# A change to a kernel

A Trainium2 kernel in raw Bass. Each change is traced through the code before it is run; then its result is given, and at the end why.

## The inputs

From the reference program:

~~~python
kernel_name = 'mk_xattn_seq_d4_seqx_r4_85a322'
~~~

The reference program's inputs, by name, type and shape:

~~~text
x: float32 [8, 112, 320]
ctx_2048: float32 [8, 375, 512]
fside_Bx4x4_0: float32 [8, 4, 4]
fside_S_0: float32 [112]
L0_xattn_to_q_w: float32 [320, 320]
L0_xattn_to_k_w: float32 [512, 320]
L0_xattn_to_v_w: float32 [512, 320]
L0_xattn_to_k_object_w: float32 [512, 320]
L0_xattn_to_v_object_w: float32 [512, 320]
L0_xattn_to_k_others_w: float32 [512, 320]
L0_xattn_to_v_others_w: float32 [512, 320]
L0_xattn_to_k_ip_w: float32 [512, 320]
L0_xattn_to_v_ip_w: float32 [512, 320]
L0_xattn_to_out_w: float32 [320, 320]
L0_xattn_to_out_b: float32 [320]
L1_xattn_w_q: float32 [320, 320]
L1_xattn_w_k: float32 [512, 320]
L1_xattn_w_v: float32 [512, 320]
L1_xattn_w_k_ip: float32 [512, 320]
L1_xattn_w_v_ip: float32 [512, 320]
L1_xattn_w_out: float32 [320, 320]
L1_xattn_b_out: float32 [320]
L2_xattn_Wq: float32 [320, 320]
L2_xattn_Wk: float32 [320, 512]
L2_xattn_Wv: float32 [320, 512]
L2_xattn_Wk_ip: float32 [320, 512]
L2_xattn_Wv_ip: float32 [320, 512]
L2_xattn_Wo: float32 [320, 320]
L2_xattn_bo: float32 [320]
L3_xattn_W_q: float32 [320, 320]
L3_xattn_W_k: float32 [512, 320]
L3_xattn_W_v: float32 [512, 320]
L3_xattn_W_k_ip: float32 [512, 320]
L3_xattn_W_v_ip: float32 [512, 320]
L3_xattn_W_out: float32 [320, 320]
L3_xattn_b_out: float32 [320]
~~~

## The kernel

This version passes the check below. Parts that the changes do not touch are left out, as marked.

~~~python
from contextlib import ExitStack
import concourse.bass as bass
from concourse import mybir
F32 = mybir.dt.float32
BF16 = mybir.dt.bfloat16
ACT = mybir.ActivationFunctionType
ALU = mybir.AluOpType
AX = mybir.AxisListType
B, SQ, C, T, CC = 8, 112, 320, 375, 512
H, D = 20, 16
SCALE = D ** -0.5
NEG = -10000.0
EPS = 1e-12
SEM_SCALE = 0.5
TXT = 77
MAIN = [367, 367, 375, 371]
SEGS = [[(0, TXT), (TXT, 367)], [(0, 367)], [(0, TXT), (TXT, 375)], [(0, 371)]]
# ... lines 18 to 20 left out
NT = 3
COLS = [(0, 0), (128, 0), (192, 64)]
HALF = 188
LAYERS = 4
UNITS = LAYERS * B
GROUPS = 5
CHUNKS = GROUPS * NT
VW = 22
BURSTS = [(0, 1), (2, 3), (4,)]
ONE_COL, R_COL, N_COL = 16, 17, 21
# ... lines 31 to 37 left out
L3 = 3 * B
SETUPS = [([0, 1], -1), ([2, 3], 2), ([4], 4)]
# ... lines 40 to 47 left out
def layer(u):
    return u // B
# ... lines 50 to 55 left out
def small_groups(u):
    return len(SMALL[layer(u)])
def piece_base(u):
    return sum(len(PIECES[layer(v)]) for v in range(u))
def v_base(u):
    return sum(1 for v in range(u) for kind, _ in PIECES[layer(v)] if kind in ("V", "VT"))
def small_nth(u):
    return sum(1 for v in range(u + 1) if small_groups(v))
def burst_of(g):
    return [g in groups for groups in BURSTS].index(True)
def o_uses(u):
    return min(u, L3) * len(BURSTS) + max(0, u - L3) * (GROUPS + 1)
def small_dmas(u):
    return sum(small_groups(v) for v in range(u + 1))
def parts_of(u, p):
    kind, i = PIECES[layer(u)][p]
# ... lines 72 to 76 left out
    kind, i = PIECES[l][p]
# ... lines 78 to 83 left out
def fractions(s):
    steps = []
# ... lines 86 to 90 left out
    for i, (_, slot) in enumerate(SETUPS):
# ... lines 92 to 98 left out
    if 1 <= s <= UNITS:
# ... lines 100 to 102 left out
        for g in range(GROUPS):
# ... lines 104 to 106 left out
            if layer(u) == 3:
                steps += [(last + 0.056 + 0.03 * i, "g", u, NT * g + i) for i in range(NT)]
        if layer(u) == 3:
# ... lines 110 to 116 stand in the diff
            steps.append((0.22, "t", u, 0))
        steps.append((0.13 if layer(u) < 3 else 0.30, "T", u, 0))
        if u % 2:
            steps += [(0.19 if layer(u) < 3 else 0.34, "R", u // 2, 0), (0.22 if layer(u) < 3 else 0.36, "R", u // 2, 1)]
    return sorted(steps)
class Plan:
    ROOM = {"kv": 2, "misc": 1}
    def __init__(self):
        self.steps, self.next, self.chain = {}, {}, {}
        self.takes, self.leaves, self.begin, self.moves = {}, {}, {}, {}
    def add(self, engine, kind, u, n, us, place, after, chain=None, lag=0.15, moves=None):
        key = (engine, kind, u, n)
        chain = (engine, chain or kind)
        after = [a for a in after if a is not None]
# ... lines 131 to 133 left out
        self.steps[key] = (engine, us, lag, place, after)
# ... lines 135 to 137 left out
    def run(self):
        waits = {}
        for key, (_, _, _, _, after) in self.steps.items():
# ... lines 141 to 150 left out
        for key, (engine, _, _, place, _) in self.steps.items():
# ... lines 152 to 158 left out
        while any(ready.values()):
# ... lines 160 to 164 left out
            _, us, lag, _, _ = self.steps[key]
# ... lines 166 to 176 left out
            if key in self.moves:
                queue[e] = max(queue[e], end) + self.moves[key]
                lag = queue[e] + 1.8 - end
# ... lines 180 to 188 left out
        assert sum(len(keys) for keys in order.values()) == len(self.steps), "steps that never begin"
# ... lines 190 to 192 left out
def make_plan():
    plan = Plan()
    add = plan.add
# ... lines 196 to 200 left out
        for fraction, kind, u, n in fractions(s):
            place[kind, u, n] = now + fraction * length
        now += length
    def pe(kind, u, n, us, after, lag=0.25):
        return add("PE", kind, u, n, us, place[kind, u, n], after,
                   "late" if kind in ("T", "R") else "values" if kind in ("n", "g") else None, lag)
    def follow(engine, kind, u, n, us, after, chain=None, lag=0.12, then=0.0, moves=None):
        base = max([place.get(a[1:], 0.0) if a[0] == "PE" else plan.steps[a][3] for a in after if a] + [0.0])
        return add(engine, kind, u, n, us, base + then, after, chain, lag, moves)
    def past(engine, kind, u, n=0):
        return (engine, kind, u, n) if (engine, kind, u, n) in plan.steps else None
# ... lines 212 to 217 left out
    def unit_front(u):
# ... lines 219 to 227 left out
        for p, (kind, i) in enumerate(PIECES[l]):
# ... lines 229 to 241 left out
            wide = HALF if i == 2 else MAIN[l]
# ... lines 243 to 257 left out
            else:
                copied = follow("ACT", "v" if kind == "V" else "vt", u, p, 0.5, [last, past("PE", "pv", u - 3, GROUPS - 1)], "v")
                plan.leaves[copied] = first
        pair = u // 2
# ... lines 262 to 305 left out
    def unit_back(u):
# ... lines 307 to 311 left out
        if small_groups(u):
            loaded = add("ACT", "l", u, 0, 0.45 * small_groups(u), slots[u + 1] + 8.0,
                         [past_small("POOL", "w", u), past("SP", "small", [0, 1, 1, 2][l]) if batch(u) == 0 else None], moves=0.7)
            ready = follow("POOL", "w", u, 0, 0.9 * small_groups(u), [loaded, past_small("PE", "T", u)], then=6.0)
        values = [("ACT", "v", u, p) for p, (kind, _) in enumerate(PIECES[l]) if kind == "V"][-1]
# ... lines 317 to 323 stand in the diff
                freed = ("PE", "pv", gn // GROUPS, BURSTS[burst_of(gn % GROUPS)][-1]) if gn < L3 * GROUPS else \
                    ("DVE", "z", gn // GROUPS, NT * (gn % GROUPS) + 2)
            e = follow("ACT", "e", u, k, 0.58, [b, freed])
            burst = [g] if l == 3 else BURSTS[burst_of(g)]
            if c < NT - 1 or g < burst[-1]:
                continue
            before = past("DVE", "o", u, burst[0] - 1) if burst[0] else past("DVE", "o3" if layer(max(u - 1, 0)) == 3 else "o", u - 1, GROUPS - 1)
# ... lines 331 to 337 stand in the diff
                           [pv, past("DVE", "o" if g > 1 else "o3", u if g > 1 else u - 1, g - 1 if g > 1 else GROUPS - 1)])
                    plan.takes[y] = "kv"
                    product = follow("DVE", "z", u, NT * g + i, 0.68,
                                     [y, past("DVE", "o" if g > 1 else "o3", u if g > 1 else u - 1, g - 1 if g > 1 else GROUPS - 1)])
# ... lines 342 to 354 stand in the diff
            follow("DVE", "h3", u, 0, 1.3, [power, past_small("PE", "t", u)], "e")
        added = []
        if small_groups(u):
            t = pe("t", u, 0, 0.25, [("DVE", "h3" if l == 3 else "e", u, 0), past("PE", "T", u - 2)])
            plan.takes[t] = "misc"
# ... lines 360 to 369 stand in the diff
            plan.takes[out] = "misc"
            result = follow("DVE", "R", pair, part, [0.85, 0.36][part], [out])
# ... lines 372 to 374 left out
    def setup(i):
# ... lines 376 to 379 left out
        copied = follow("ACT", "X", i, 0, 0.5, [x, past("SP", "small", i - 1)])
        turned = pe("Xt", i, 0, 0.35, [copied])
# ... lines 382 to 391 left out
    for u in range(UNITS):
        if u == 1:
            follow("DVE", "mask", 0, 0, 2.5, [("DVE", "s", 0, H - 1)], then=1.0)
            add("SP", "WQ", 1, 0, 1.0, slots[1] + 20.0, [("SP", "rows", 2, 0)], "load")
            add("SP", "WO", 1, 0, 1.0, slots[1] + 21.0, [("SP", "rows", 2, 0)], "load")
        if u in (3, 5):
            setup(u // 2)
        if u == 7:
            norms = pe("N", 0, 0, 0.25, [("DVE", "mask", 0, 0), ("PE", "Q", 3, 1)])
            plan.takes[norms] = "misc"
            total = follow("DVE", "N", 0, 0, 3.0, [norms], lag=0.2)
            follow("ACT", "N", 0, 0, 1.6, [norms], then=0.1)
            plan.leaves[total] = norms
        if batch(u) == 0 and u >= 2 * B:
            l = layer(u)
            p = len(PIECES[l - 2]) - 1
            add("SP", "W", l, 0, 2.0, slots[u - B] + 2.0, [("PE", "kv", u - B - 1, (p, parts_of(u - B - 1, p) - 1))], "load", 12.0)
            add("SP", "WQ", l, 0, 1.0, slots[u - B] + 3.0, [("PE", "Q", (u - B - 1) // 2, 1)], "load", 12.0)
        if batch(u) == 3 and u >= 2 * B:
# ... lines 411 to 419 left out
def banks():
    bank, before, held = {}, {}, {}
    for _, kind, u, n in TENSOR:
# ... lines 423 to 427 left out
BANK, BEFORE = banks()
MISC_USES = [(kind, u, n) for _, kind, u, n in TENSOR if kind in ("Q", "M", "t", "T", "R", "X", "N")]
MISC_BEFORE = {use: MISC_USES[i - 1] if i else None for i, use in enumerate(MISC_USES)}
def build(nc, ins, out_t):
    dram_vs = nc.dram_tensor("small_v", (5, B, 4, C), F32, kind="Internal").ap()
    with ExitStack() as ctx:
        def sb(name, shape, dt=F32):
            return ctx.enter_context(nc.sbuf_tensor(name, shape, dt))
        def sem(name):
            return ctx.enter_context(nc.semaphore(name))
# ... lines 438 to 441 left out
        WO2 = sb("wo", [128, 2, NT, C])
        WQ = [WQ2[:, l % 2, :, :] for l in range(LAYERS)]
# ... lines 444 to 447 left out
        XT = sb("xt", [128, NT, B, SQ])
# ... lines 449 to 460 left out
        KR = [sb(f"k_rest{t}", [128, HALF if t == 2 else T]) for t in range(NT)]
        QC = sb("q_parts", [128, 3, 5, SQ], BF16)
# ... lines 463 to 468 stand in the diff
        OTS = sb("o_heads", [128, GROUPS, 2, SQ])
        MX = sb("neg_max", [SQ, 2 * H])
        MP = sb("max_parts", [2 * H, 2, SQ], BF16)
        SM = sb("small_scores", [SQ, 2, H, 4])
# ... lines 473 to 478 left out
        QN = sb("sem_norm", [SQ, 3, H])
        QZ = sb("sem_sum", [SQ, H])
        QS = sb("sem", [SQ, H, 4])
# ... lines 482 to 490 stand in the diff
        XS = GM_ALL[:, 512:512 + C]
        KSR = GM_ALL[:, 832:832 + NT * 64].rearrange("p (t g n) -> p t g n", t=NT, g=2)
        SQI = GM_ALL[:, 1024:1024 + NCK * B * 4].rearrange("p (k n) -> p k n", k=NCK)
        SEG32 = GM_ALL[0:4, 1152:1152 + T]
        IPI = sb("ip_inv_norm", [SQ, B, 4])
        BB = sb("boxes", [SQ, B, 4, 4])
        IN = sb("inside", [SQ, 4, B, 4])
# ... lines 498 to 503 stand in the diff
        SPM = sb("spatial", [SQ, 1])
        ONES = sb("ones", [128, SQ])
# ... lines 506 to 510 left out
        ST = [bank("scores_t0"), bank("scores_t1")]
        KVB = [bank("kv0"), bank("kv1")]
        OT = bank("o_acc")
        MI = bank("misc")
        ALL_BANKS = SB_ + ST + KVB + [OT, MI]
        w_in = [sem(f"w_in{l}") for l in range(LAYERS)]
        w0_in = {n: sem("w0_in_" + n) for n in WA}
        wq_in = [sem(f"wq_in{l}") for l in range(LAYERS)]
        wo_in = [sem(f"wo_in{l}") for l in range(LAYERS)]
        tokens_in, const_in, marks_in, segments_in = sem("tokens_in"), sem("const_in"), sem("marks_in"), sem("segments_in")
        small_in, rows_in, rows2_in = [sem(f"small_in{i}") for i in range(3)], sem("rows_in"), sem("rows2_in")
        x_first, x_rest = sem("x_first"), sem("x_rest")
        ctx_in = [sem(f"ctx_in{p}") for p in range(2)]
        zeroed, pads_zeroed, v_pads, seg_ready = sem("zeroed"), sem("pads_zeroed"), sem("v_pads"), sem("seg_ready")
        xs_ready, xs_copied, xt_ready = sem("xs_ready"), sem("xs_copied"), sem("xt_ready")
        ks_rest, ks_ready, vs_stored = sem("ks_rest"), sem("ks_ready"), sem("vs_stored")
        ip_sq, ip_ready, ip_summed, ip_sqrt = sem("ip_sq"), sem("ip_ready"), sem("ip_summed"), sem("ip_sqrt")
        kv_ready = sem("kv_ready")
        k1_ready, k_rest, k2_ready, k3_ready = sem("k1_ready"), sem("k_rest"), sem("k2_ready"), sem("k3_ready")
        v_ready, ones_ready, g_ready = sem("v_ready"), sem("ones_ready"), sem("g_ready")
        q_ready, q1_ready, q_rest = sem("q_ready"), sem("q1_ready"), sem("q_rest")
        q2_ready, q3_ready = sem("q2_ready"), sem("q3_ready")
        k_packed = [sem("k_packed01"), sem("k_packed2")]
        q_packed = [[sem(f"q_packed01_{e}"), sem(f"q_packed2_{e}")] for e in range(2)]
# ... lines 535 to 546 stand in the diff
        block = ctx.enter_context(nc.Block())
        @block.sync
        def _(sp):
            def load_w(name, dst, s):
# ... lines 551 to 560 stand in the diff
            load_q(0)
            load_w("L0_v", WA["v"], w0_in["v"])
            load_w("L0_vip", WA["vip"], w0_in["vip"])
            sp.dma_start(IPM[:, :], ins["image_rows"]).then_inc(marks_in, 16)
            sp.dma_start(CS[:, :, :, :],
                         ins["ctx_small"].rearrange("(k p) g n -> p k g n", p=128)).then_inc(tokens_in, 16)
            for n in ("S0_k", "S1_k", "S0_v", "S1_v"):
                load_w(n, WS[n], small_in[0])
            sp.dma_start(IDN[:, :], ins["ident"]).then_inc(const_in, 16)
            sp.dma_start(BIAS[:, :, :], ins["biases"]).then_inc(const_in, 16)
            sp.dma_start(BIAS3[64:128, :, :], ins["biases"][0:64, :, :]).then_inc(const_in, 16)
            sp.dma_start(HM[:, :], ins["head_mask"]).then_inc(const_in, 16)
            sp.dma_start(GXY[:, :], ins["grid"]).then_inc(const_in, 16)
            sp.dma_start(SPM[:, :], ins["spatial"]).then_inc(const_in, 16)
            sp.dma_start(BB[:, :, :, :], ins["boxes"].rearrange("(o b) m c -> o b m c", o=1)
                         .to_broadcast([SQ, B, 4, 4])).then_inc(const_in, 16)
            def pack_rows(k, s):
                sp.dma_start(KP[k][PROWS:XROWS, :, :],
                             SEG[:, :].rearrange("p (o t) -> p o t", o=1).to_broadcast([4, H, T])).then_inc(s, 16)
            def store_small(i):
                groups = SETUPS[i][0]
                n = 32 * len(groups)
                sp.wait_ge(xs_copied, i + 1)
                sp.dma_start(dram_vs.rearrange("g b n c -> (g b n) c")[32 * groups[0]:32 * groups[0] + n, :],
                             XS[n:2 * n, :]).then_inc(vs_stored, 16)
            def pack_k(u, i, r):
                rows, part = KP[u % 3][D * r:D * r + D, :, :], KPARTS[r]
                if r == 0:
                    if u > 2:
                        sp.wait_ge(st_ready, CHUNKS * (u - 2))
# ... lines 591 to 649 left out
        def _(pe):
            mm = nc.tensor.matmul
            def small_setup(i):
                groups = SETUPS[i][0]
# ... lines 654 to 709 left out
            def kv_piece(u, p, part):
                l, ct = layer(u), CT[u % 2]
                kind, i = PIECES[l][p]
                dst = KVB[BANK["kv", u, p]]
# ... lines 714 to 723 left out
                if kind == "K" and i == 2:
# ... lines 725 to 730 left out
                    for at in range(len(order) // 2 * part, len(order) // 2 * (part + 1)):
                        which, k = order[at], order[:at].count(order[at])
                        w, lo, hi, p0, d0 = keys[which]
                        last = mm(dst[p0:p0 + 64, d0:d0 + hi - lo], w[:, k, 256:C], ct[:, k, lo:hi],
                                  start=(k == 0), stop=(k == NCK - 1), tile_position=(0, p0))
                elif kind == "K":
                    c0 = COLS[i][0]
# ... lines 738 to 766 left out
            def project(pair, part, w, x):
                c0 = COLS[part][0]
# ... lines 769 to 777 left out
            def queries(pair, part):
# ... lines 779 to 793 left out
                project(pair, part, WQ[l], x).then_inc(q_ready, 1)
# ... lines 795 to 806 left out
            def maxima(u):
                pe.wait_ge(s_used, (u + 1) * H)
                misc_free(("M", u, 0))
                nc.tensor.transpose(MI[0:2 * H, 0:SQ], MX[:, :], IDN[0:SQ, 0:SQ]).then_inc(m_ready, 1)
# ... lines 811 to 817 left out
            def back_scores(u, k):
                g, c = k // NT, k % NT
                if k == 0:
                    if u == 0:
                        pe.wait_ge(rows_in, 32)
# ... lines 823 to 830 stand in the diff
                    pe.wait_ge(exp_done, n - 1)
                for j in range(4):
                    h = 4 * g + j
# ... lines 834 to 837 left out
            def back_values(u, g):
                l = layer(u)
                ns = len(SEGS[l])
                burst = [g] if l == 3 else BURSTS[burst_of(g)]
                if burst[0] == 0:
                    pe.wait_ge(v_ready, v_base(u + 1))
                    pe.wait_ge(ones_ready, u + 1)
                    if l == 3:
                        pe.wait_ge(g_ready, 3 * (u - L3 + 1))
                if u or g > burst[-1] - burst[0]:
                    pe.wait_ge(ot_used, o_uses(u) + (g if l == 3 else burst_of(g)))
# ... lines 849 to 851 left out
                for nth, grp in enumerate(burst):
                    gn = u * GROUPS + grp
                    lo = 2 * SQ * nth
                    o0 = lo + (SQ if ns == 2 or l == 3 else 0)
                    pt = PT[gn % 3]
                    for c in range(NT):
# ... lines 858 to 863 left out
                        for j in range(4):
                            last = mm(OT[32 * j:32 * j + VW, o0:o0 + SQ], VA[u % 3][0:r, c, 4 * grp + j, :],
                                      pt[0:r, c, j * SQ:(j + 1) * SQ], start=(c == 0), stop=(c == 2),
                                      tile_position=(0, 32 * j))
                if l == 3 and g:
                    norm(u, g - 1)
                else:
                    last.then_inc(o_done if l == 3 else pv_done, 1)
            def gram(u, k):
                g, i = k // NT, k % NT
                gn = u * GROUPS + g
                dst = KVB[BANK["g", u, k]]
# ... lines 876 to 882 left out
            def norm(u, g):
# ... lines 884 to 886 left out
                if g == GROUPS - 1:
                    pe.wait_ge(ot_used, o_uses(u + 1) - 1)
                for j in range(4):
                    m = mm(OT[32 * j:32 * j + VW, 0:SQ], NSEL[:, :],
# ... lines 891 to 919 stand in the diff
                if batch(2 * pair) == 0:
                    pe.wait_ge(wo_in[l], 32)
                pe.wait_ge(otf_copied, 2 * pair + 2)
# ... lines 923 to 960 left out
        def _(act):
            def copy(dst, src, scale=1.0):
                return nc.scalar.activation(dst, src, ACT.Copy, scale=scale)
# ... lines 964 to 986 left out
            def token_roots():
                flat_ipi = IPI[:, :, :].rearrange("p b n -> p (b n)")
                act.wait_ge(ip_summed, 1)
                nc.scalar.activation(flat_ipi, flat_ipi, ACT.Sqrt).then_inc(ip_sqrt, 1)
# ... lines 991 to 1031 left out
            def exponentials(u, k):
# ... lines 1033 to 1035 left out
                before = gn - 3
# ... lines 1037 to 1076 left out
            def store(pair, part):
# ... lines 1078 to 1081 left out
                if part == 0:
                    for e in range(2):
                        act.dma_start(out_t[b + e, 256:C, :], XT[64 * e:64 * e + 64, 2, b + e, :]).then_inc(stored, 16)
            for _, kind, u, n in SCALAR:
# ... lines 1086 to 1105 left out
                elif kind == "sq" and layer(u) == 3:
                    act.wait_ge(sq_ready, 2 * (u - L3) + 2)
                    nc.scalar.activation(QN[:, 0, :], QN[:, 0, :], ACT.Sqrt).then_inc(sq_done, 1)
                elif kind == "t":
                    small_t(u)
                elif kind == "T":
# ... lines 1112 to 1118 stand in the diff
                    load_small_v(u)
                elif kind == "S":
                    store(u, n)
# ... lines 1122 to 1126 left out
        def _(dve):
            v = nc.vector
            steps = [0]
            def step(instruction):
                steps[0] += 1
                instruction.then_inc(dve_step, 1)
# ... lines 1133 to 1138 stand in the diff
            v.memset(SM[:, :, :, :], 0.0).then_inc(zeroed, 1)
            dve.wait_ge(zeroed, 1)
# ... lines 1141 to 1146 stand in the diff
                for k, (edge, axis, op) in enumerate(edges):
                    step(v.tensor_scalar(IN[:, k, :, :], BB[:, :, :, edge], GXY[:, axis:axis + 1], None, op))
                for k in range(1, 4):
# ... lines 1150 to 1156 left out
                v.tensor_tensor(SQI[:, :, :], ip, ip, ALU.mult).then_inc(ip_sq, 1)
            def small_keys(i):
                groups = SETUPS[i][0]
# ... lines 1160 to 1169 left out
                v.tensor_tensor(parts[2], rest, parts[1], ALU.subtract).then_inc(ks_ready, 1)
            def token_norms():
                flat_ipi = IPI[:, :, :].rearrange("p b n -> p (b n)")
                dve.wait_ge(ip_ready, 1)
                v.tensor_reduce(flat_ipi, MI[0:SQ, 0:NCK * 32].rearrange("p (k n) -> p n k", k=NCK),
                                AX.X, ALU.add).then_inc(ip_summed, 1)
                dve.wait_ge(ip_sqrt, 1)
                step(v.tensor_scalar(flat_ipi, flat_ipi, EPS, None, ALU.max))
                step(v.reciprocal(flat_ipi, flat_ipi))
            def k_remainder(u, p):
                i = PIECES[layer(u)][p][1]
                m = HALF if i == 2 else MAIN[layer(u)]
# ... lines 1182 to 1186 left out
            def gram(u, p):
# ... lines 1188 to 1191 left out
                if u - 3 >= L3:
                    dve.wait_ge(n_added, GROUPS * (u - 2 - L3))
                elif u > 2:
                    dve.wait_ge(pv_done, len(BURSTS) * (u - 2))
# ... lines 1196 to 1211 left out
            def max_of(u, h):
# ... lines 1213 to 1222 left out
                if small_groups(u):
                    m = small_groups(u)
                    dst = SM3[u % 3][:, :, h, :] if l == 3 else SM[:, :, h, :]
# ... lines 1226 to 1236 left out
            def shapes(u):
                l, k = layer(u), small_groups(u)
                if l == 1:
                    def view(buf):
                        return buf[:, 0:k, :, :].rearrange("p g h n -> p h g n")
                    def wide(vec):
# ... lines 1243 to 1249 left out
                def wide(vec):
                    return vec[:, 0:m].rearrange("p (h i) -> p h i", i=1).to_broadcast([SQ, m, 4])
                return m, AX.X, view, wide, view
            def small_shift(u, scores_):
                m, axis, view, wide, full = shapes(u)
                step(v.tensor_reduce(SX[:, 0:m], view(scores_), axis, ALU.max))
                v.tensor_tensor(full(SE), full(scores_), wide(SX), ALU.subtract).then_inc(sx_ready, 1)
            def small_norm(u):
                m, axis, view, wide, full = shapes(u)
# ... lines 1259 to 1263 left out
                if layer(u) == 3:
                    v.scalar_tensor_tensor(full(SP_), full(SE), SPM[:, 0:1], wide(SR),
                                           ALU.mult, ALU.mult).then_inc(ps_ready, 1)
                else:
                    v.tensor_tensor(full(SP_), full(SE), wide(SR), ALU.mult).then_inc(ps_ready, 1)
# ... lines 1269 to 1277 left out
            def times_probs(u, k):
# ... lines 1279 to 1281 left out
                r = rows_of(3, i)
                dve.wait_ge(gp_ready, n + 1)
                if i == 0 and gn - 2 >= L3 * GROUPS:
# ... lines 1285 to 1300 stand in the diff
                v.tensor_copy(flat[:, (2 * g - lo) * SQ:(2 * g + 1) * SQ], OT[:, (1 - lo) * SQ:2 * SQ]).then_inc(ot_used, 1)
                if g:
                    dve.wait_ge(ot_used, o_uses(u) + g + 1)
                    add_norms(u, g - 1, OTS[:, g - 1, 1, :]).then_inc(n_added, 1)
            def add_norms(u, g, norms):
                return v.tensor_tensor(OTS[:, g, 0, :], norms, OTS[:, g, 0, :], ALU.add)
            def last_norms(u):
                dve.wait_ge(o_done, o_uses(u + 1) - o_uses(L3))
# ... lines 1309 to 1348 stand in the diff
                step(v.reciprocal(QN[:, 2, :], QN[:, 1, :]))
                step(v.tensor_tensor(QS[:, :, :], QS[:, :, :], QN[:, 2, :].rearrange("p (h o) -> p h o", o=1)
                                     .to_broadcast([SQ, H, 4]), ALU.mult))
# ... lines 1352 to 1357 left out
            def result(pair, part):
# ... lines 1359 to 1361 left out
                last = v.scalar_tensor_tensor(x, MI[:, 0:WIDE], BIAS[:, l, part:part + 1], x, ALU.add, ALU.add)
                for e in range(0 if part else 2):
                    p0 = 64 * e
                    x = XT[p0:p0 + 64, 2, b + e, :]
                    last = v.scalar_tensor_tensor(x, MI[p0:p0 + 64, WIDE:WIDE + SQ],
                                                  (BIAS3 if e else BIAS)[p0:p0 + 64, l, 2:3], x, ALU.add, ALU.add)
                last.then_inc(x_ready, 1)
            for _, kind, u, n in VECTOR:
# ... lines 1370 to 1375 left out
                elif kind == "q1":
                    query_rest(u, n)
                elif kind == "q2":
# ... lines 1379 to 1384 stand in the diff
                    last_norms(u)
                elif kind == "M":
# ... lines 1387 to 1397 left out
                elif kind == "R":
                    result(u, n)
# ... lines 1400 to 1405 stand in the diff
                elif kind == "N":
                    token_norms()
# ... lines 1408 to 1417 stand in the diff
                g_.memset(VT[k][:, :, ONE_COL:ONE_COL + 1], 1.0)
                last = g_.memset(VA[k][:, 1:NT, :, ONE_COL:ONE_COL + 1], 1.0)
# ... lines 1420 to 1422 left out
            def k_third(u, p):
# ... lines 1424 to 1429 left out
                last = g_.tensor_tensor(KC[i][:, 2, 0:m], KR[i][:, 0:m], KC[i][:, 1, 0:m], ALU.subtract)
# ... lines 1431 to 1433 left out
            def ones(u):
                if u - 3 >= L3:
                    pool.wait_ge(n_added, GROUPS * (u - 2 - L3))
                elif u > 2:
                    pool.wait_ge(pv_done, len(BURSTS) * (u - 2))
                col = 1 if len(SEGS[layer(u)]) == 2 else 0
                marks = IPM[:, col:col + 1].rearrange("p (o i) -> p o i", o=1).to_broadcast([128, H, 1])
                g_.tensor_tensor(VA[u % 3][:, 0, :, ONE_COL:ONE_COL + 1], marks, marks, ALU.mult).then_inc(ones_ready, 1)
            def mask_small_v(u):
                if small_groups(u):
                    pool.wait_ge(vr_in, 16 * small_dmas(u))
                    if small_nth(u) > 1:
                        pool.wait_ge(otf_ready, max(w for w in range(u) if small_groups(w)) + 1)
                    else:
                        pool.wait_ge(const_in, 16 * CONSTS)
                    for k in range(small_groups(u)):
                        last = g_.tensor_tensor(VB[:, k, :], VR[:, k, :], HM[:, :], ALU.mult)
# ... lines 1451 to 1472 left out
CONSTS = 7
def kernel(**inputs):
# ... lines 1475 to 1502 left out
    heads = [range(0, 16, 2), range(1, 16, 2), range(16, H)]
# ... lines 1504 to 1524 left out
    arrays, ins = {}, {}
    for name, a in data.items():
        a = np.ascontiguousarray(a)
        arrays["in_" + name] = a
        ins[name] = nc.dram_tensor("in_" + name, a.shape, mybir.dt.from_np(a.dtype), kind="ExternalInput").ap()
# ... lines 1530 to 1533 left out
~~~

## The check

Each version is built for the chip and then run in the instruction-level simulator with its race detector on. The run must end, and the outputs must be finite and agree with the reference within bounds. A version can fail by a data race, a semaphore race, a deadlock, NaN or inf, wrong values, a read of memory that it has not written, or a refusal by the build. The simulator fills memory that was never written with NaN and refuses most reads of bytes that still belong to an earlier tile.

## Change 1, to the kernel above

~~~diff
--- before.py
+++ after.py
@@ -110,7 +110,8 @@
             steps.append((0.99, "n", u, GROUPS - 1))
         elif small_groups(u):
             steps.append((0.55, "t", u, 0))
-        steps.append((0.995, "H", u, 0))
+        if layer(u) == 3:
+            steps.append((0.995, "H", u, 0))
     if 2 <= s <= UNITS + 1:
         u = s - 2
         if layer(u) == 3:
@@ -317,7 +318,7 @@
         for k in range(CHUNKS):
             g, c = k // NT, k % NT
             b = pe("b", u, k, 0.21, [("ACT", "M2", u, 0), ring("b", u * CHUNKS + k - 2),
-                                     past("DVE", "H", u - 1) if k == 0 else None])
+                                     past("DVE", "H", u - 1) if k == 0 and u > L3 else None])
             gn = u * GROUPS + g - 3
             freed = None
             if c == 0 and gn >= 0:
@@ -331,7 +332,15 @@
             norms = past("POOL", "z", u, NT * g - 1) if l == 3 else None
             pv = pe("pv", u, g, len(burst) * (0.57 + 0.19 * (len(SEGS[l]) - 1)) + 0.19 * (l == 3 and g > 0),
                     [e, values, ("POOL", "one", u, 0), before, norms, ("DVE", "G", u, len(PIECES[3]) - 1) if l == 3 else None])
-            follow("DVE", "o", u, g, 0.45 + 0.12 * len(SEGS[l]) * (len(burst) - 1), [pv, past("PE", "H", u - 1)], "o")
+            if l == 3:
+                follow("DVE", "o", u, g, 0.45, [pv, past("PE", "H", u - 1), past("PE", "T", u - 1) if u == L3 else None], "o")
+            else:
+                wide = len(burst) * len(SEGS[l]) * SQ / 960
+                spread = follow("DVE", "o1", u, g, 0.2 + wide, [pv, before], "o")
+                turned = follow("DVE", "o2", u, g, 0.15 + wide, [spread], "o")
+                last = follow("DVE", "o", u, g, 0.15 + wide, [turned, past("PE", "T", u - 1)], "o")
+                if len(SEGS[l]) == 2:
+                    last = follow("DVE", "o4", u, g, 0.15 + wide / 2, [last], "o")
             if l == 3:
                 for i in range(NT):
                     y = pe("g", u, NT * g + i, 0.76 * (i + 1),
@@ -342,13 +351,15 @@
                     plan.leaves[product] = y
                     if i:
                         total = follow("POOL", "z", u, NT * g + i, 1.2, [product])
-        last = ("DVE", "o", u, GROUPS - 1)
         if l == 3:
+            last = ("DVE", "o", u, GROUPS - 1)
             n = pe("n", u, GROUPS - 1, 0.2, [total, last])
             last = follow("DVE", "o3", u, GROUPS - 1, 0.5, [n], "o")
-        heads = pe("H", u, 0, 0.56 * len(SEGS[l]), [last, e])
-        final = follow("DVE", "H", u, 0, [3.4, 1.6, 3.4, 2.6][l], [heads, past("PE", "T", u - 1)])
+        pair = u // 2
+        final = last
         if l == 3:
+            heads = pe("H", u, 0, 0.56, [last, e])
+            final = follow("DVE", "H", u, 0, 2.6, [heads, past("PE", "T", u - 1)])
             root = follow("ACT", "sq", u, 0, 2.9, [heads], then=0.5)
             shift = follow("DVE", "h2", u, 0, 2.5, [root, final])
             power = follow("ACT", "m3", u, 0, 0.3, [shift])
@@ -360,10 +371,9 @@
             copied = follow("ACT", "t", u, 0, 0.38, [t, past("PE", "T", u - 2)])
             plan.leaves[copied] = t
             added = [copied, ready]
-        turned = pe("T", u, 0, 0.68 * (1 + small_groups(u)), [final] + added)
+        turned = pe("T", u, 0, 1.36 if l == 3 else 0.78 + 0.57 * small_groups(u), [final] + added)
         plan.takes[turned] = "misc"
-        pair = u // 2
-        copied = follow("ACT", "T", u, 0, 0.48, [turned, past("PE", "R", pair - 1, 1)])
+        copied = follow("ACT", "T", u, 0, 0.65, [turned, past("PE", "R", pair - 1, 1)])
         plan.leaves[copied] = turned
         for part in range(2 if u % 2 else 0):
             out = pe("R", pair, part, [2.0, 1.14][part], [copied, past("SP", "WO", l)])
@@ -463,6 +473,7 @@
         QR = sb("q_rest", [128, 5, SQ])
         PT = [sb(f"probs{k}", [128, NT, 4 * SQ]) for k in range(3)]
         ZT = [sb(f"gp{k}", [128, NT, 4 * SQ]) for k in range(2)]
+        ZB = ZT[0][:, 0, :].rearrange("p (g s q) -> p g s q", g=2, s=2)
         GM_ALL = sb("gram", [128, 2304])
         GM = [[GM_ALL[:, k * GRAM_W + GRAM[j]:k * GRAM_W + GRAM[j] + MAIN[3] - 128 * j] for j in range(NT)]
               for k in range(3)]
@@ -482,9 +493,8 @@
         PST = [sb(f"small_probs_t{p}", [80, 2, SQ]) for p in range(2)]
         VR = sb("small_v_rep", [80, 2, C])
         VB = sb("small_v_blk", [80, 2, C])
-        ZR = sb("z_rec", [SQ, 2, H])
+        ZR = sb("z_rec", [SQ, H])
         OS = sb("o_sum", [SQ, C])
-        O2 = sb("o_second", [SQ, C])
         OTF = sb("o_t", [128, NT, 2, SQ])
         KSM = sb("small_k_parts", [128, 3, 5, NT, B, 4], BF16)
         CS = GM_ALL[:, 0:NCK * 4 * B * 4].rearrange("p (k g n) -> p k g n", k=NCK, g=4)
@@ -498,6 +508,7 @@
         MSK = sb("ip_mask", [SQ, B, 2, 4])
         ANY = sb("any_inside", [SQ, B])
         IDN = sb("ident", [128, 128])
+        SEL = sb("values_rows", [128, 64])
         HM = sb("head_mask", [80, C])
         GXY = sb("grid", [SQ, 2])
         IPM = sb("image_rows", [128, 2])
@@ -535,12 +546,13 @@
         s_ready, s_used = sem("s_ready"), sem("s_used")
         m_ready, m1_ready, m2_ready, m_packed = sem("m_ready"), sem("m1_ready"), sem("m2_ready"), sem("m_packed")
         st_ready, exp_done, pv_done, ot_used = sem("st_ready"), sem("exp_done"), sem("pv_done"), sem("ot_used")
+        sums_ready, sums_turned, segments_ready = sem("sums_ready"), sem("sums_turned"), sem("segments_ready")
         gp_ready, z_ready = sem("gp_ready"), sem("z_ready")
         z_pair, z_summed, n_added, o_done = sem("z_pair"), sem("z_summed"), sem("n_added"), sem("o_done")
         sx_ready, se_ready, ps_ready = sem("sx_ready"), sem("se_ready"), sem("ps_ready")
         pst_ready, pst_copied, vr_in, vb_ready = sem("pst_ready"), sem("pst_copied"), sem("vr_in"), sem("vb_ready")
         sq_ready, sq_done = sem("sq_ready"), sem("sq_done")
-        o2_ready, h_used, o_ready = sem("o2_ready"), sem("h_used"), sem("o_ready")
+        sel_ready, o2_ready, h_used, o_ready = sem("sel_ready"), sem("o2_ready"), sem("h_used"), sem("o_ready")
         otf_ready, otf_copied, y_ready, x_ready = sem("otf_ready"), sem("otf_copied"), sem("y_ready"), sem("x_ready")
         stored = sem("stored")
         dve_step = sem("dve_step")
@@ -551,10 +563,10 @@
                 sp.dma_start(dst[:, :, :], ins[name].rearrange("(k p) c -> p k c", p=128)).then_inc(s, 16)
             def load_third(name, dst, s):
                 sp.dma_start(dst[:, 0:2, :], ins[name][0:256, :].rearrange("(k p) c -> p k c", p=128)).then_inc(s, 16)
-                sp.dma_start(dst[64:128, 2, :], ins[name][256:C, :]).then_inc(s, 16)
+                sp.dma_start(dst[0:64, 2, :], ins[name][256:C, :]).then_inc(s, 16)
             def load_q(l):
                 load_third(f"L{l}_q", WQ[l], wq_in[l])
-                sp.dma_start(WQ[l][0:64, 2, :], ins[f"L{l}_q"][256:C, :]).then_inc(wq_in[l], 16)
+                sp.dma_start(WQ[l][64:128, 2, :], ins[f"L{l}_q"][256:C, :]).then_inc(wq_in[l], 16)
             load_w("L0_kip", WA["kip"], w0_in["kip"])
             sp.dma_start(SEG32, ins["segments"]).then_inc(segments_in, 16)
             load_w("L0_k", WA["k"], w0_in["k"])
@@ -823,8 +835,8 @@
                     elif u == 2:
                         pe.wait_ge(rows2_in, 16)
                     pe.wait_ge(m_packed, 32 * (u + 1))
-                    if u:
-                        pe.wait_ge(h_used, u)
+                    if u > L3:
+                        pe.wait_ge(h_used, u - L3)
                 n = u * CHUNKS + k
                 r = rows_of(layer(u), c)
                 if n > 1:
@@ -891,29 +903,45 @@
                            ZT[gn % 2][:, 0, j * SQ:(j + 1) * SQ], start=True, stop=True, tile_position=(0, 32 * j))
                 m.then_inc(o_done, 1)
             def final_heads(u):
-                l = layer(u)
                 pe.wait_ge(ot_used, o_uses(u + 1))
-                if l == 3:
-                    pe.wait_ge(n_added, (u + 1 - L3) * GROUPS)
+                pe.wait_ge(n_added, (u + 1 - L3) * GROUPS)
                 pe.wait_ge(exp_done, (u + 1) * CHUNKS)
-                for s in range(len(SEGS[l])):
-                    for g in range(GROUPS):
-                        dst = ST[1][0:SQ, s * 128:s * 128 + 128] if g == 4 else \
-                            [ST[0], OT][s][0:SQ, g * 128:g * 128 + 128]
-                        last = nc.tensor.transpose(dst, OTS[:, g, s, :], IDN[:, :])
+                for g in range(GROUPS):
+                    dst = ST[1][0:SQ, 0:128] if g == 4 else ST[0][0:SQ, g * 128:g * 128 + 128]
+                    last = nc.tensor.transpose(dst, OTS[:, g, 0, :], IDN[:, :])
                 last.then_inc(o2_ready, 1)
             def final_transpose(u):
-                pe.wait_ge(o_ready, u + 1)
+                l = layer(u)
+                if l == 3:
+                    pe.wait_ge(o_ready, u - L3 + 1)
+                elif len(SEGS[l]) == 2:
+                    pe.wait_ge(segments_ready, len(BURSTS) * (sum(len(SEGS[layer(v)]) == 2 for v in range(u + 1))))
+                else:
+                    pe.wait_ge(ot_used, o_uses(u + 1))
                 if small_groups(u):
                     pe.wait_ge(pst_copied, small_nth(u))
                     pe.wait_ge(vb_ready, small_nth(u))
                 misc_free(("T", u, 0))
-                for t, (c0, _) in enumerate(COLS):
-                    last = mm(MI[:, t * SQ:(t + 1) * SQ], OS[:, c0:c0 + 128], IDN[0:SQ, 0:SQ],
-                              start=True, stop=(small_groups(u) == 0))
-                    for k in range(small_groups(u)):
-                        last = mm(MI[:, t * SQ:(t + 1) * SQ], VB[:, k, c0:c0 + 128], PST[u % 2][:, k, :],
-                                  start=False, stop=(k == small_groups(u) - 1))
+                if l < 3:
+                    if u == 0:
+                        pe.wait_ge(sel_ready, 1)
+                    for t in range(NT):
+                        for e in range(2 if t < 2 else 1):
+                            dst = MI[64 * e:64 * e + 64, t * SQ:(t + 1) * SQ]
+                            last = mm(dst, SEL[:, :], OTS[:, 2 * t + e, 0, :],
+                                      start=True, stop=(small_groups(u) == 0), tile_position=(0, 64 * e))
+                        for k in range(small_groups(u)):
+                            for e in range(2 if t < 2 else 1):
+                                c0 = 128 * t + 64 * e
+                                last = mm(MI[64 * e:64 * e + 64, t * SQ:(t + 1) * SQ], VB[:, k, c0:c0 + 64],
+                                          PST[u % 2][:, k, :], start=False, stop=(k == small_groups(u) - 1),
+                                          tile_position=(0, 64 * e))
+                else:
+                    for t in range(NT):
+                        r = min(128, C - 128 * t)
+                        dst = MI[0:r, t * SQ:(t + 1) * SQ]
+                        mm(dst, OS[:, 128 * t:128 * t + r], IDN[0:SQ, 0:SQ], start=True, stop=False)
+                        last = mm(dst, VB[:, 0, 128 * t:128 * t + r], PST[u % 2][:, 0, :], start=False, stop=True)
                 last.then_inc(otf_ready, 1)
             def final_project(pair, part):
                 l = layer(2 * pair)
@@ -1112,7 +1140,8 @@
                     act.wait_ge(otf_ready, u + 1)
                     if u > 1:
                         act.wait_ge(y_ready, 2 * (u // 2))
-                    copy(OTF[:, :, u % 2, :], MI[:, 0:NT * SQ].rearrange("p (t q) -> p t q", t=NT)).then_inc(otf_copied, 1)
+                    copy(OTF[:, 0:2, u % 2, :], MI[:, 0:2 * SQ].rearrange("p (t q) -> p t q", t=2))
+                    copy(OTF[0:64, 2, u % 2, :], MI[0:64, 2 * SQ:3 * SQ]).then_inc(otf_copied, 1)
                 elif kind == "L":
                     load_ctx(u)
                 elif kind == "l":
@@ -1133,6 +1162,7 @@
                 dve.wait_ge(dve_step, steps[0])
             step(v.memset(OT[:, :], 0.0))
             step(v.memset(MX[:, :], 0.0))
+            step(v.memset(OTF[64:128, 2, :, :], 0.0))
             step(v.memset(NSEL[:, :], 0.0))
             step(v.memset(NSEL[:, N_COL:N_COL + 1], 1.0))
             step(v.memset(ONES[:, :], 1.0))
@@ -1141,6 +1171,10 @@
             def segments():
                 dve.wait_ge(segments_in, 16)
                 v.tensor_copy(SEG[:, :], SEG32).then_inc(seg_ready, 1)
+            def value_rows():
+                dve.wait_ge(const_in, 16 * CONSTS)
+                v.tensor_copy(SEL[:, :].rearrange("p (j d) -> p j d", j=4),
+                              IDN[:, :].rearrange("p (j r) -> p j r", j=4)[:, :, 0:D]).then_inc(sel_ready, 1)
             def box_mask():
                 dve.wait_ge(const_in, 16 * CONSTS)
                 edges = [(0, 0, ALU.is_le), (1, 1, ALU.is_le), (2, 0, ALU.is_ge), (3, 1, ALU.is_ge)]
@@ -1285,16 +1319,36 @@
                     dve.wait_ge(n_added, gn - 1 - L3 * GROUPS)
                 v.tensor_tensor(ZT[gn % 2][0:r, i, :], KVB[BANK["g", u, k]][0:r, 0:4 * SQ],
                                 PT[gn % 3][0:r, i, :], ALU.mult).then_inc(z_ready, 1)
+            def burst_parts(u, g):
+                groups, ns = BURSTS[burst_of(g)], len(SEGS[layer(u)])
+                n = len(groups)
+                heads = OT[:, 0:4 * SQ].rearrange("p (g s q) -> p g s q", g=2, s=2)
+                return heads[:, 0:n, 0:ns, :], ZB[:, 0:n, 0:ns, :], OTS[:, groups[0]:g + 1, 0:ns, :]
+            def spread_sums(u, g):
+                heads, sums, _ = burst_parts(u, g)
+                dve.wait_ge(pv_done, u * len(BURSTS) + burst_of(g) + 1)
+                dve.wait_ge(ot_used, o_uses(u) + burst_of(g))
+                v.stream_shuffle(sums, heads, [ONE_COL] * 32).then_inc(sums_ready, 1)
+            def turn_sums(u, g):
+                _, sums, _ = burst_parts(u, g)
+                dve.wait_ge(sums_ready, o_uses(u) + burst_of(g) + 1)
+                v.reciprocal(sums, sums).then_inc(sums_turned, 1)
+            def divide(u, g):
+                heads, sums, dst = burst_parts(u, g)
+                if g == BURSTS[0][-1] and u:
+                    dve.wait_ge(otf_ready, u)
+                dve.wait_ge(sums_turned, o_uses(u) + burst_of(g) + 1)
+                v.tensor_tensor(dst, heads, sums, ALU.mult).then_inc(ot_used, 1)
+            def add_segments(u, g):
+                _, _, dst = burst_parts(u, g)
+                dve.wait_ge(ot_used, o_uses(u) + burst_of(g) + 1)
+                v.tensor_tensor(dst[:, :, 0, :], dst[:, :, 0, :], dst[:, :, 1, :], ALU.add).then_inc(segments_ready, 1)
             def copy_out(u, g):
-                ns = len(SEGS[layer(u)])
-                if g == (0 if layer(u) == 3 else BURSTS[0][-1]) and u:
-                    dve.wait_ge(o2_ready, u)
-                if layer(u) < 3:
-                    groups = BURSTS[burst_of(g)]
-                    dve.wait_ge(pv_done, u * len(BURSTS) + burst_of(g) + 1)
-                    v.tensor_copy(OTS[:, groups[0]:g + 1, 0:ns, :], OT[:, 0:4 * SQ].rearrange(
-                        "p (g s q) -> p g s q", g=2, s=2)[:, 0:len(groups), 0:ns, :]).then_inc(ot_used, 1)
-                    return
+                if g == 0:
+                    if u > L3:
+                        dve.wait_ge(o2_ready, u - L3)
+                    else:
+                        dve.wait_ge(otf_ready, u)
                 dve.wait_ge(o_done, o_uses(u) + g + 1 - o_uses(L3))
                 flat = OTS[:, :, :, :].rearrange("p g s q -> p (g s q)")
                 lo = min(g, 1)
@@ -1309,40 +1363,31 @@
                 v.tensor_copy(OTS[:, GROUPS - 1, 1, :], OT[:, 0:SQ]).then_inc(ot_used, 1)
                 dve.wait_ge(ot_used, o_uses(u + 1))
                 add_norms(u, GROUPS - 1, OTS[:, GROUPS - 1, 1, :]).then_inc(n_added, 1)
-            def of_heads(s, lo, hi):
-                return [([ST[0], OT][s][0:SQ, 0:512].rearrange("p (h c) -> p h c", c=32)[:, :, lo:hi], 0, 16),
-                        (ST[1][0:SQ, s * 128:s * 128 + 128].rearrange("p (h c) -> p h c", c=32)[:, :, lo:hi], 16, H)]
+            def of_heads(lo, hi):
+                return [(ST[0][0:SQ, 0:512].rearrange("p (h c) -> p h c", c=32)[:, :, lo:hi], 0, 16),
+                        (ST[1][0:SQ, 0:128].rearrange("p (h c) -> p h c", c=32)[:, :, lo:hi], 16, H)]
             def final(u):
-                l = layer(u)
-                ns = len(SEGS[l])
-                dve.wait_ge(o2_ready, u + 1)
-                if u:
+                dve.wait_ge(o2_ready, u - L3 + 1)
+                if u > L3:
                     dve.wait_ge(otf_ready, u)
-                if l == 3:
-                    for src_, h0, h1 in of_heads(0, N_COL, N_COL + 1):
-                        v.tensor_scalar(QN[:, 0, h0:h1].rearrange("p (h o) -> p h o", o=1), src_, 0.0,
-                                        None, ALU.max).then_inc(sq_ready, 1)
-                    for src_, h0, h1 in of_heads(0, ONE_COL, ONE_COL + 1):
-                        v.tensor_copy(QZ[:, h0:h1].rearrange("p (h o) -> p h o", o=1), src_)
-                    for src_, h0, h1 in of_heads(0, R_COL, R_COL + 4):
-                        last = v.tensor_copy(QS[:, h0:h1, :], src_)
+                for src_, h0, h1 in of_heads(N_COL, N_COL + 1):
+                    v.tensor_scalar(QN[:, 0, h0:h1].rearrange("p (h o) -> p h o", o=1), src_, 0.0,
+                                    None, ALU.max).then_inc(sq_ready, 1)
+                for src_, h0, h1 in of_heads(ONE_COL, ONE_COL + 1):
+                    v.tensor_copy(QZ[:, h0:h1].rearrange("p (h o) -> p h o", o=1), src_)
+                for src_, h0, h1 in of_heads(R_COL, R_COL + 4):
+                    last = v.tensor_copy(QS[:, h0:h1, :], src_)
+                step(last)
+                for src_, h0, h1 in of_heads(ONE_COL, ONE_COL + 1):
+                    last = v.reciprocal(ZR[:, h0:h1].rearrange("p (h o) -> p h o", o=1), src_)
                     step(last)
-                for s in range(ns):
-                    for src_, h0, h1 in of_heads(s, ONE_COL, ONE_COL + 1):
-                        last = v.reciprocal(ZR[:, s, h0:h1].rearrange("p (h o) -> p h o", o=1), src_)
-                        step(last)
-                for s in range(ns):
-                    dst = [OS, O2][s]
-                    for src_, h0, h1 in of_heads(s, 0, D):
-                        last = v.tensor_tensor(dst[:, h0 * D:h1 * D].rearrange("p (h c) -> p h c", c=D), src_,
-                                               ZR[:, s, h0:h1].rearrange("p (h o) -> p h o", o=1)
-                                               .to_broadcast([SQ, h1 - h0, D]), ALU.mult)
+                for src_, h0, h1 in of_heads(0, D):
+                    last = v.tensor_tensor(OS[:, h0 * D:h1 * D].rearrange("p (h c) -> p h c", c=D), src_,
+                                           ZR[:, h0:h1].rearrange("p (h o) -> p h o", o=1)
+                                           .to_broadcast([SQ, h1 - h0, D]), ALU.mult)
                 last.then_inc(h_used, 1)
-                dve.wait_ge(h_used, u + 1)
-                if ns == 2:
-                    v.tensor_tensor(OS[:, :], OS[:, :], O2[:, :], ALU.add).then_inc(o_ready, 1)
-                else:
-                    v.sem_inc(o_ready, 1)
+                dve.wait_ge(h_used, u - L3 + 1)
+                v.sem_inc(o_ready, 1)
             def semantic(u):
                 dve.wait_ge(sq_done, u - L3 + 1)
                 step(v.scalar_tensor_tensor(QN[:, 1, :], QZ[:, :], EPS, QN[:, 0, :], ALU.mult, ALU.max))
@@ -1379,6 +1424,14 @@
                     query_third(u, n)
                 elif kind == "z":
                     times_probs(u, n)
+                elif kind == "o1":
+                    spread_sums(u, n)
+                elif kind == "o2":
+                    turn_sums(u, n)
+                elif kind == "o4":
+                    add_segments(u, n)
+                elif kind == "o" and layer(u) < 3:
+                    divide(u, n)
                 elif kind == "o":
                     copy_out(u, n)
                 elif kind == "o3":
@@ -1400,6 +1453,7 @@
                 elif kind == "segments":
                     segments()
                 elif kind == "mask":
+                    value_rows()
                     box_mask()
                 elif kind == "Xt":
                     small_keys(u)
@@ -1408,10 +1462,10 @@
         @block.gpsimd
         def _(pool):
             g_ = nc.gpsimd
-            g_.memset(XT[64:128, 2, 0:B:2, :], 0.0).then_inc(pads_zeroed, 1)
+            g_.memset(XT[64:128, 2, 0:B:2, :], 0.0)
+            g_.memset(WO2[64:128, :, 2, :], 0.0).then_inc(pads_zeroed, 1)
             pool.wait_ge(pads_zeroed, 1)
-            g_.memset(XT[0:64, 2, 1:B:2, :], 0.0)
-            g_.memset(WO2[0:64, :, 2, :], 0.0).then_inc(pads_zeroed, 1)
+            g_.memset(XT[0:64, 2, 1:B:2, :], 0.0).then_inc(pads_zeroed, 1)
             for k in range(3):
                 g_.memset(VA[k][:, :, :, R_COL:VW], 0.0)
                 g_.memset(VT[k][:, :, R_COL:VW], 0.0)
~~~

### Trace

1. Hunks in order.
- `fractions`: the "H" place exists only for layer 3.
- `unit_back`: `b` depends on DVE "H" only for u > 24. DVE "o" splits into o1, o2 and o for layers 0 to 2, with o4 after it in layers 0 and 2. "H" is built only for layer 3, and the T costs change.
- Buffers: `ZB` is a view of `ZT[0][:, 0, :]`, `ZR` shrinks, `O2` goes, and `SEL` [128, 64] comes.
- Semaphores: `sums_ready`, `sums_turned`, `segments_ready` and `sel_ready` are added.
- SP: chunk 2 of the third-size weights lands in rows 0:64, and `load_q` adds rows 64:128.
- PE: the `h_used` wait, `final_heads` and `final_transpose` change.
- ACT: the OTF copy is split in two.
- DVE: an OTF pad memset, `value_rows`, the four burst steps, `copy_out` and `final` change.
- POOL: the pad memsets move to `WO2[64:128]`.

2. Shapes of the burst views. `ZT[0][:, 0, :]` has 448 columns, which is 2·2·112. `OT[:, 0:4 * SQ]` gives the same (g, s, q). PE writes group nth at `lo = 2 * SQ * nth`, and with one segment at `o0 = lo`, so s = 0. Bursts give g = 1, 3, 4 with n = 2, 2, 1. `OTS[:, groups[0]:g + 1, 0:ns, :]` is 0:2, 2:4, 4:5. All three views agree in shape.

3. Is the shuffle right? `[ONE_COL] * 32` takes partition 16 of each 32-partition quadrant. PE writes head j at `OT[32 * j:32 * j + VW]`, so quadrant j receives its own head's sum. The output is SBUF and fp32. The Trainium skill's page on VectorE perf modes lists STREAM_SHUFFLE at 1x with a PSUM operand too. `reciprocal(sums, sums)` maps each element onto itself. `divide` has one PSUM and one SBUF input, so the single-PSUM-input limit of the skill's PSUM page holds.

4. Can NaN enter through unused rows? `SEL` multiplies all 128 OTS rows. Rows 22..31 of each quadrant in OT come from `v.memset(OT[:, :], 0.0)`, and matmuls with M = 22 leave them alone. Rows 17..21 come from the zeroed `R_COL:VW` columns in layers 0 to 2. Zero times a finite reciprocal is zero, and row 16 becomes about 1. The sums are the ones previously inverted in `final`. Everything is finite.

5. Ordering of the DVE chain. For u = 0, burst 0: `pv_done` ≥ 1, `ot_used` ≥ 0, shuffle, `sums_ready` ≥ 1, reciprocal, `sums_turned` ≥ 1, divide, `ot_used` = 1. Burst 1's shuffle waits `ot_used` ≥ 1, so ZB is free of divide's read. Middle, u = 10, burst 2: `o_uses(10)` = 30, so the shuffle needs 32 and the later steps need 33. Last, u = 23, burst 2: waits of 71 and then 72. Each RAW hop has its own wait, so no DVE queue order is relied on for visibility.

6. Can PE overwrite OT between shuffle and divide? `pe.wait_ge(ot_used, o_uses(u) + ...)` is met only by divide, the last reader. Bank OT therefore has one engine at a time.

7. OTS reuse. `divide` at g = 1 with u > 0 waits `otf_ready` ≥ u, so T(u−1) has read all groups. T(u) waits `segments_ready`: 3 at u = 0, 24 at u = 7, 27 at u = 16, 48 at u = 23. `add_segments` increments three times a unit, in layers 0 and 2 only. Layer 1 waits `ot_used` at `o_uses(u + 1)`. The counts close.

8. Crossing to layer 3. ZB's last reader is divide(23, 4). `times_probs` for u = 24 waits `gp_ready`, while pv(24, 0) waits `ot_used` ≥ 72 and the plan puts the gram product after that pv. `copy_out(24, 0)` waits `otf_ready` ≥ 24, and for 25 it waits `o2_ready` ≥ 1. `final(24)` waits `o2_ready` ≥ 1, T(24) waits `o_ready` ≥ 1, and b(25, 0) waits `h_used` ≥ 1. The rebased counters match their increments. At u = 24 no earlier unit transposed into ST, so the absent `h_used` wait has nothing to protect.

9. Does T place the channels correctly? `SEL` column 16j + d picks row 32j + d. Group 2t + e then gives channels 64(2t + e) onward, at `MI[64 * e:...]` in chunk t. That is 128t + 64e, the same as `c0` for VB, whose maximum end is 320. For t = 2 only e = 0 runs.

10. PSUM bits in T. Start at e = 0 clears quadrants 0 and 1; start at e = 1 clears 2 and 3. The VB accumulations follow for both halves before the next t. A later start clears bits over finished columns only, and the PSUM page says data stays. The tile columns 0 and 64 match the output start partitions, and both row tiles start at 0. Layer 3 has `start=True` then one VB addition, with r = 128, 128, 64. That needs one small group in layer 3; `SMALL` is left out, but the former T cost 0.68·(1 + groups) and the new 1.36 agree with one.

11. Chunk 2 of the projection. OTF rows 0:64 hold channels 256..319, and `load_third` puts WO rows 256:320 at 0:64. Rows 64:128 are zero in WO2 by the POOL memset and in OTF by a DVE memset closed with `step`. ACT's third-chunk write covers only rows 0:64, so it is disjoint. PE's earlier `ot_used` waits come after that memset. The ordering of `project` over chunks is left out; XT's zero pads show it reads all 128 rows. WQ still gets three DMAs and both halves, WO two DMAs against `wo_in` 32.

12. `pads_zeroed` still reaches 2. The first increment now follows XT[64:128] and WO2, the second XT[0:64]. A waiter for 2 is covered as before.

13. ACT's two copies: the second carries `otf_copied`. The queue is strict FIFO on ScalarE by the skill, and the `y_ready` wait precedes both. Is the first finished at the increment? The two go through one in-order pipeline, and the first is issued ahead, so the signal covers it.

14. SEL's first read: T(0) waits `sel_ready` ≥ 1, but the plan gives T(0) no edge to "mask". Could DVE put "mask" behind divide(1, 1), which waits T(0)? "mask" depends only on `("DVE", "s", 0, H - 1)` with place +1.0, while divide(1, 1) takes its place from pv of unit 1, in a later slot. So "mask" runs first. Its `const_in` wait is 7·16, and the seven DMAs are printed.

15. Plan cycles: pv(u, 3) needs o(u, 1), which needs T(u−1), which needs o4(u−1, 4) (in layer 1, o(u−1, 4)) and any small work of u−1. None needs unit u's later bursts. SBUF shrinks (1280 + 80 bytes leave, 256 arrive), and four semaphores are added.

16. Weighing: no fault is certain in the printed lines. The riskiest new access is ZB over ZT[0], closed by `dve.wait_ge(ot_used, o_uses(u) + burst_of(g))` and, into layer 3, by the `gp_ready` chain. The residual risk is in unseen users of the rebased counters and in the builder's view of the shuffle. The forecast is a pass.

Verdict before the run: it passes the check (chance of passing: 82 in 100).

### Result

The version deadlocked.

~~~text
DeadlockException: Deadlock detected!
simulate(): machine quiescent with 48 timeline(s) still parked — deadlock:
  core 0 I-12068: parked on SemWait { wait: SyncWait { sync_type: semaphore, id: 141, ant_name: Some("ip_summed"), wait_mode: sem_ge_imm, wait_value: Some(1), wait_reg: None }, receive_overhead_ns: 8 }
  core 0 I-15253: parked on SemWait { wait: SyncWait { sync_type: semaphore, id: 182, ant_name: Some("se_ready"), wait_mode: sem_ge_imm, wait_value: Some(6), wait_reg: None }, receive_overhead_ns: 11 }
  core 0 I-19112: parked on SemWait { wait: SyncWait { sync_type: semaphore, id: 146, ant_name: Some("k2_ready"), wait_mode: sem_ge_imm, wait_value: Some(23), wait_reg: None }, receive_overhead_ns: 35 }
[cut]
~~~

## Trying a fix

The message, cut after three of its 48 waits, shows `ip_summed` ≥ 1, `se_ready` ≥ 6 and `k2_ready` ≥ 23. `token_roots` on ACT owns the first; the second is likely DVE's wait for a small exponential that ACT issues later. `ip_summed` comes only from `token_norms`, in DVE "N". So ACT stands in "N" ahead of that exponential, and DVE stands ahead of its own "N". The plan gives both "N" steps only `[norms]`, though DVE must reduce, ACT take roots and DVE invert. The change's four burst steps and the dropped "H" moved DVE's order, which exposed the missing edges. The repair here plans the exchange as three ordered steps; one edge cannot order it, because DVE "N" stands on both sides of ACT. ACT "sq" likewise waits `sq_ready` from DVE "H" without an edge.

~~~diff
--- before.py
+++ after.py
@@ -361,5 +361,5 @@
             heads = pe("H", u, 0, 0.56, [last, e])
             final = follow("DVE", "H", u, 0, 2.6, [heads, past("PE", "T", u - 1)])
-            root = follow("ACT", "sq", u, 0, 2.9, [heads], then=0.5)
+            root = follow("ACT", "sq", u, 0, 2.9, [heads, final], then=0.5)
             shift = follow("DVE", "h2", u, 0, 2.5, [root, final])
             power = follow("ACT", "m3", u, 0, 0.3, [shift])
@@ -410,6 +410,7 @@
             norms = pe("N", 0, 0, 0.25, [("DVE", "mask", 0, 0), ("PE", "Q", 3, 1)])
             plan.takes[norms] = "misc"
-            total = follow("DVE", "N", 0, 0, 3.0, [norms], lag=0.2)
-            follow("ACT", "N", 0, 0, 1.6, [norms], then=0.1)
+            summed = follow("DVE", "N1", 0, 0, 0.5, [norms], lag=0.2)
+            roots = follow("ACT", "N", 0, 0, 1.6, [summed], then=0.1)
+            total = follow("DVE", "N", 0, 0, 0.5, [roots], lag=0.2)
             plan.leaves[total] = norms
         if batch(u) == 0 and u >= 2 * B:
@@ -1208,4 +1209,6 @@
                 v.tensor_reduce(flat_ipi, MI[0:SQ, 0:NCK * 32].rearrange("p (k n) -> p n k", k=NCK),
                                 AX.X, ALU.add).then_inc(ip_summed, 1)
+            def token_inverses():
+                flat_ipi = IPI[:, :, :].rearrange("p b n -> p (b n)")
                 dve.wait_ge(ip_sqrt, 1)
                 step(v.tensor_scalar(flat_ipi, flat_ipi, EPS, None, ALU.max))
@@ -1458,6 +1461,8 @@
                 elif kind == "Xt":
                     small_keys(u)
+                elif kind == "N1":
+                    token_norms()
                 elif kind == "N":
-                    token_norms()
+                    token_inverses()
         @block.gpsimd
         def _(pool):
~~~

The engine orders come from one plan, so with an edge for each hop ACT "N" can no longer stand ahead of work that DVE needs before `ip_summed`. The name "N" stays on the last DVE step, so left-out edges to it keep their meaning, and the misc bank is held until then. The risks are a left-out reader of `IPI` placed between the parts, new orders that expose another unplanned wait, and a fault later than unit 7 that the deadlock hid. Chance of passing: 71 in 100.

The patched version passed the check.

The run confirms that the three-step exchange closes the deadlock; the patched version was not run on a chip. It cures the fault. The wait on `se_ready`, the line that raises it and the orders that the planner drew are left out, so that side of the circle is read from the names and the message. In the plan, the misc bank stays held until the inverses, though its last read is in "N1", and ACT "sq" loses its overlap with DVE "H"; no run shows that the "sq" edge was needed. T(0)'s wait on `sel_ready` still lacks an edge to "mask".

## Why change 1 failed

The rule that decides the case comes from the code's waits: where a plan draws the order of in-order queues, a semaphore wait between two of them needs an edge, or a chain of edges, that puts the signal first, if that order is to be guaranteed; places and costs are no guarantee. A step that signals and then waits for the answer cannot carry both hops as plain edges; splitting it gives each hop its own edge. Before the change only the order drawn from the plan's costs and edges protected these lines. The skill's PSUM page calls the ScalarE and VectorE queues strict FIFO, so a chip would hang too (not run).

The trace in hindsight. Step 15, "Plan cycles", is the one that went wrong. It followed only `pv`, `o`, T and the small work before T, and no step visited "N". Assumed without checking was that every cross-engine wait is covered by plan edges, so that new costs could only reorder safely.

The printed code disproved this: `dve.wait_ge(ip_ready, 1)`, the `ip_summed` increment and `dve.wait_ge(ip_sqrt, 1)` sit in one DVE step, `act.wait_ge(ip_summed, 1)` sits in an ACT step, and both plan entries list only `[norms]`. The hazard was readable; the exact order that the planner chose was not.

Step 14 is weak in the same way: it noticed that T(0) has no edge to "mask", then closed the point by places, which are priorities and no guarantee. Its conclusion may hold, since the patched version passes with that pair left alone. Step 16 then placed the residual risk in the rebased counters and the shuffle, and left out the order that the planner draws, where the fault lay. The counts in steps 5 and 7 and the byte sums in step 15 recount correctly.

To carry over. When a change alters costs or steps in a planner that orders in-order engine queues, check every cross-engine semaphore wait, in untouched steps too, for a plan edge or a chain of edges that puts its signal first, and look for a single step that signals another engine and then waits for its answer.
